# A change to a kernel

A Trainium2 kernel in raw Bass. Each change is traced through the code before it is run; then its result is given, and at the end why.

## The inputs

From the reference program:

~~~python
kernel_name = 'mk_xattn_ffn_d1_seqx_r8_f1d4cc'
~~~

The reference program's inputs, by name, type and shape:

~~~text
x: float32 [16, 64, 512]
ctx_4096: float32 [16, 64, 512]
fside_Bx32xSxS2_0: float32 [16, 32, 64, 64]
mask_BxSxS2_bk0: bool [16, 64, 64]
L0_xattn_Wq: float32 [512, 4096]
L0_xattn_Wk: float32 [512, 4096]
L0_xattn_Wv: float32 [512, 4096]
L0_xattn_Wo: float32 [4096, 512]
L0_ffn_base_W: float32 [512, 512]
L0_ffn_base_b: float32 [512]
L0_ffn_router_W: float32 [15, 512]
L0_ffn_router_b: float32 [15]
L0_ffn_A: float32 [8, 16, 512]
L0_ffn_B: float32 [8, 512, 16]
L0_ffn_expert_map: int32 [15]
~~~

## The kernel

This version passes the check below. Parts that the changes do not touch are left out, as marked.

~~~python
from contextlib import ExitStack
import concourse.bass as bass
from concourse import mybir
F32 = mybir.dt.float32
F32R = mybir.dt.float32r
U32 = mybir.dt.uint32
U8 = mybir.dt.uint8
I32 = mybir.dt.int32
ALU = mybir.AluOpType
ACT = mybir.ActivationFunctionType
AX = mybir.AxisListType
P = 128
B, S, D, H, DH = 16, 64, 512, 32, 128
T = B * S
NT = T // P
DC = D // P
# ... lines 17 to 31 left out
NV, NK, NQ = 16, 16, 16
# ... lines 33 to 35 left out
QA = NV + NK
QB = QA + 1
def is_q(n):
    return n == Q0 or n > QA
def block_of_q(m):
    return QA + m if m else Q0
# ... lines 42 to 49 left out
for n_ in range(3, QA + 1):
    ORDER += [(n_, 1), (n_ - 1, 3), (n_, 2), (n_ - 1, 4), (n_, 6), (n_, 7), (n_, 5)]
ORDER += [(QA, 3), (QB, 1), (QA, 4), (QB, 2), (QB, 6), (QB, 7), (QB, 5), (QB + 1, 1), (QB, 3), (QB, 4)]
# ... lines 53 to 65 left out
def xattn_ffn(nc, x, ctx_in, bias_in, mask_in, Wq, Wk, Wv, Wo, base_W, base_b, router_W, router_b,
# ... lines 67 to 69 left out
    out_d = out.rearrange("(a c) s d -> (c s) a d", c=2)
# ... lines 71 to 81 left out
    x_hbm = nc.dram_tensor("x_hbm", (NT, P, D), F32).ap()
    w_hbm = nc.dram_tensor("w_hbm", (NFW, P, D), F32).ap()
    p_hbm = nc.dram_tensor("p_hbm", (H, P, NB * S), F32).ap()
    with ExitStack() as stack:
# ... lines 86 to 95 left out
        wo = [[at(f"wo_{part}{i}", R0 + 32768 + 8192 * i + 4096 * n, [P, 2, D], F32R)
# ... lines 97 to 99 left out
        a_raw = at("a_raw", R0 + 18432, [P, D])
        r_raw = at("r_raw", R0 + 20480, [32, D])
        a_back, r_back, b_back = w_stage[1], w_stage[2], w_stage[0]
        bw_raw = at("bw_raw", R0 + 24576, [P, DC, D])
        r0 = R0 + 49152
        bb = at("bb", r0, [P, D])
# ... lines 106 to 129 left out
        fw = [at("fw_hi_", R1 + 32768, [P, DC, D], F32R), at("fw_lo_", R1 + 40960, [P, DC, D], F32R)]
# ... lines 131 to 134 left out
        bt = [at("bt_hi", R2 + 8192, [P, D], F32R), at("bt_lo", R2 + 10240, [P, D], F32R)]
        R3 = 129024
        ctx = at("ctx", R3, [P, NT, D])
        y = at("y", R3, [P, NT, D])
# ... lines 139 to 154 left out
        xn = at("xn", R5 + 4096, [P, 2, D])
# ... lines 156 to 158 left out
        wo_raw = at("wo_raw", R5 + 12288, [P, 2, D])
# ... lines 160 to 163 left out
        xn2 = at("xn2", R6, [P, NX, D])
        hwT_hi = at("hwT_hi", R6 + 8192, [P, 2, P], F32R)
        hwT_lo = at("hwT_lo", R6 + 8192 + 1024, [P, 2, P], F32R)
# ... lines 167 to 190 left out
        pF = [pY[0], pY[1], pP[0], pP[1]]
# ... lines 192 to 222 left out
        put = [[sem(f"put{i}_{n}") for n in range(4)] for i in range(2)]
        stored = sem("stored")
# ... lines 225 to 246 left out
        o_full, o_hi, o_lo = sem("o_full"), sem("o_hi"), sem("o_lo")
# ... lines 248 to 253 left out
        yb_made, f_full, out_made = sem("yb_made"), sem("f_full"), sem("out_made")
        block = stack.enter_context(nc.Block())
        def ffn_weight(n, part):
# ... lines 257 to 263 left out
            else:
                dst, src = bt[part][:, :].rearrange("p (c m) -> p c m", c=DC), b_back[:, :, :]
# ... lines 266 to 270 left out
        def raw_block(w, r, c):
            raw, width = raw_of(w)
            return raw[:, 2 * r:2 * r + 2, c * width:(c + 1) * width]
# ... lines 274 to 299 left out
        def wait_piece(eng, n, i):
            if not is_q(n):
                if n >= 2:
                    eng.wait_ge(put[n % 2][i], 16 * (n // 2))
            elif n > QA:
                eng.wait_ge(s_full, 2 * (n - QA) - 1 + i % 2)
# ... lines 306 to 324 left out
        def _(sp):
# ... lines 326 to 334 left out
            def load_wk(w):
# ... lines 336 to 339 left out
                src, m = (wq_d, max(n - QA, 0)) if is_q(n) else (wk_d, min(n - NV, NK - 1))
# ... lines 341 to 365 left out
            def load_v(i):
                sp.dma_start((v if i else v0)[:, :, :], v_hbm[i // 2, :, :, i % 2 * 2 * DH:(i % 2 + 1) * 2 * DH]
                             .rearrange("t p n -> p t n")).then_inc(ld_v, 16)
# ... lines 369 to 371 left out
            def load_p(h):
                sp.wait_ge(put_p[h % 2], 16 * (h // 2))
                sp.wait_ge(o_full, 2 * (h - 1))
# ... lines 375 to 395 left out
            def store(n, i, made_):
# ... lines 397 to 401 left out
                sp.dma_start(dst, stage[n % 2][i][:, :]).then_inc(put[n % 2][i], 16)
            load_ctx(0)
            load_wv0(0, 0)
            load_ctx(1)
            load_wv0(1, 0)
            load_ctx(4)
            load_wv0(0, 1)
            load_ctx(5)
            load_wv0(1, 1)
            for t in (2, 3):
                load_ctx(t)
                load_ctx(t + 4)
            for n in range(QA):
                if n == Q0:
                    for i in range(4):
                        sp.wait_ge(put[1][i], 16 * (Q0 // 2))
                        sp.wait_ge(put[0][i], 16 * (NV // 2 + 1))
                    load_k(0)
                if 0 < n:
                    store(n - 1, 1, c12_made)
                if NV <= n:
                    load_wk(n - 10)
                if 17 <= n < 29 and n % 3 == 2:
                    x_out((n - 17) // 3)
                if n != Q0:
                    store(n, 0, c11_made)
                if 0 < n:
                    store(n - 1, 2, c21_made)
                if 17 <= n < 29 and n % 3 == 2:
                    x_back((n - 17) // 3)
                if n != Q0:
                    store(n, 3, c22_made)
                if n in (0, 4, 8):
                    load_wv(n // 4 + 1)
                if n == 6:
                    for t in range(NT):
                        sp.wait_ge(turned, 8)
                        sp.dma_start(y[:, t, :], x_d[:, t, :]).then_inc(ld_x[t], 16)
                if n == 7:
                    for f in range(2):
                        for i in range(2):
                            sp.dma_start(mask8[64 * f:64 * f + 64, i::2, :], mask_d[f, i]).then_inc(ld_mask, 16)
                if n in (9, 10):
                    sp.wait_ge(prod, DONE[0, 7])
                    load_wk(n - 5)
                if n == 20:
                    load_wo(0)
                if n in (28, 29):
                    sp.wait_ge(as_lo, 8)
                    load_bias(n - 28)
            load_wk(QA - 10)
            store(QA, 0, c11_made)
            sp.wait_ge(s_full, 2)
            load_k(1)
            for h in (2, 3):
                sp.wait_ge(s_read, h - 1)
                load_bias(h)
            store(QA, 3, c22_made)
            store(QA, 1, c12_made)
            sp.wait_ge(prod, DONE[QA, 4])
            load_v(0)
            store(QA, 2, c21_made)
            load_wk(QA - 9)
# ... lines 465 to 470 stand in the diff
                    for s in range(2):
                        sp.wait_ge(s_read, 2 * i + 3 + s)
# ... lines 473 to 483 stand in the diff
                    store_p(h + 1)
                    load_p(h)
                    load_p(h + 1)
                if i + 2 < NP:
                    sp.wait_ge(wo_l, i + 2)
                    load_wo(i + 2)
                if i == 1:
                    sp.dma_start(bw_raw[:, :, :], bw_d).then_inc(ld_ffn, 16)
                    sp.dma_start(rb[:, :], router_b.partition_broadcast(P)).then_inc(ld_small, 16)
                    sp.dma_start(mapi[:, :], emap.partition_broadcast(P)).then_inc(ld_small, 16)
                if 4 <= i < 8:
                    load_w(i - 4)
                if 3 <= i < 7:
                    store_w(i - 3)
                if 5 <= i < 9:
                    load_b(i - 5)
                if i == 7:
                    sp.dma_start(a_raw[:, :], a_d).then_inc(ld_a, 16)
                    sp.wait_ge(r_clear, 1)
                    sp.dma_start(r_raw[0:NR, :], router_W).then_inc(ld_a, 16)
                if 9 <= i < 12:
                    load_w(i - 5)
                if 8 <= i < 11:
                    store_w(i - 4)
                if i == 12:
# ... lines 509 to 517 stand in the diff
            pool.wait_ge(made0, 1)
            nc.gpsimd.affine_select(out=ident[:, :], in_=ident[:, :], compare_op=ALU.not_equal, fill=1.0,
                                    base=0, pattern=[[-1, P]], channel_multiplier=1).then_inc(made, 1)
            nc.gpsimd.memset(mhalf[:, :], -0.5).then_inc(made0, 1)
            pool.wait_ge(made0, 2)
            def rstd_of(n):
                pool.wait_ge(ve_made, n + 1)
                b = n % NX
                nc.gpsimd.tensor_tensor(rstd[:, b:b + 1], ve[:, b:b + 1], mhalf[:, :], ALU.pow).then_inc(rstd_made, 1)
            def sums_of_b(w):
                tw = tw_of(w)
                wait_raw(pool, w)
                if w == 4:
                    for slot in TW:
                        pool.wait_ge(w_lo[slot], 4)
                pool.wait_ge(w_lo[3], w)
                nc.gpsimd.tensor_tensor(tw[:, 0, :, :], raw_block(w, 1, 1), raw_block(w, 0, 1), ALU.subtract
                                        ).then_inc(tw_made, 1)
                pool.wait_ge(w_lo[2], w)
                pool.wait_ge(tw_made, 4 * w + 1)
                nc.gpsimd.tensor_tensor(tw[:, 1, :, :], tw[:, 0, :, :], raw_block(w, 0, 0), ALU.add
                                        ).then_inc(tw_made, 1)
                pool.wait_ge(w_lo[4], w)
                nc.gpsimd.tensor_tensor(tw[:, 2, :, :], raw_block(w, 0, 1), raw_block(w, 0, 0), ALU.subtract
                                        ).then_inc(tw_made, 1)
                pool.wait_ge(w_lo[6], w)
                pool.wait_ge(tw_made, 4 * w + 2)
                nc.gpsimd.tensor_tensor(tw[:, 3, :, :], raw_block(w, 1, 0), tw[:, 1, :, :], ALU.subtract
                                        ).then_inc(tw_made, 1)
            def add_mask(h):
                pool.wait_ge(ld_bias[h % 2], 64 * (h // 2 + 1))
                b = bias[h % 2]
                nc.gpsimd.tensor_tensor(b[:, :, :], b[:, :, :], madd[:, :, :], ALU.add).then_inc(bias_made, 1)
            for n in range(QA + 1):
                if n in (1, 5, 9):
                    sums_of_b(n // 4 + 1)
                if n >= NV - 1:
                    sums_of_b(wset(n + 1))
                if n == Q0 - 1:
                    pool.wait_ge(mask_made, 1)
                    add_mask(0)
                    add_mask(1)
                if 15 <= n < 27 and n % 3 == 0:
                    rstd_of((n - 15) // 3 * 2)
                    rstd_of((n - 15) // 3 * 2 + 1)
            for i in range(NP):
                if i + 22 < NSET:
                    sums_of_b(i + 22)
                if i + 1 < NP:
                    add_mask(2 * i + 2)
                    add_mask(2 * i + 3)
                if i == 6:
                    pool.wait_ge(put_w, 48)
                    nc.gpsimd.memset(r_raw[:, :], 0.0).then_inc(r_clear, 1)
            pool.wait_ge(ld_small, 48)
            for t in range(NT):
                b = t % NX
                if t >= NX:
                    pool.wait_ge(xn2_made, t - NX + 1)
                rstd_of(NT + t)
                pool.wait_ge(rstd_made, NT + t + 1)
                nc.gpsimd.tensor_scalar(shift[:, b:b + 1], mv[:, b, 0:1], rstd[:, b:b + 1], -1.0, ALU.mult,
                                        ALU.mult).then_inc(shift_made, 1)
        @block.scalar
        def _(act):
# ... lines 583 to 677 left out
            for n in range(3, QA):
# ... lines 679 to 713 left out
            def o_high(h, n):
                i, s = h // 2, h % 2
                act.wait_ge(o_full, 2 * h + n + 1)
# ... lines 717 to 735 left out
            n, w, late = QA, next_set(QA), late_set(QA)
            w2 = next_set(QB)
# ... lines 738 to 755 left out
            higher(w2, 0)
            copy_u(QB)
            exp(1, 1)
            higher(w2, 1)
            higher(w2, 2)
            copy_v(QB)
            higher(w2, 3)
            higher(w2, 4)
# ... lines 764 to 766 left out
            higher(w2, 5)
            higher(w2, 6)
# ... lines 769 to 771 left out
            for i in range(NP - 2):
                n = QA + 2 + i
# ... lines 774 to 835 left out
            for t in range(NT):
                act.wait_ge(hwT_full, t + 1)
                nc.scalar.copy(hwT_hi[:, t % 2, :], pTurn[t % 2][:, 0:P]).then_inc(hwT_h, 1)
        @block.vector
        def _(dve):
            def lower(dst, src, hi, done):
                nc.vector.tensor_tensor(dst, src, hi.bitcast(F32), ALU.subtract).then_inc(done, 1)
            def lower_w(w, slot):
                dve.wait_ge(w_hi[slot], w + 1)
                lower(w_part(w, 1)[:, slot, :, :], w_source(w, slot), w_part(w, 0)[:, slot, :, :], w_lo[slot])
            def make_c11(n):
# ... lines 847 to 849 left out
                nc.vector.tensor_tensor(piece(n, 0), y_bank(n)[:, :], c1_s[:, :], ALU.add).then_inc(c11_made, 1)
            def make_c22(n):
# ... lines 852 to 854 left out
                nc.vector.tensor_tensor(piece(n, 3), y_bank(n)[:, :], v_s[:, :], ALU.add).then_inc(c22_made, 1)
            def make_c21(n):
                dve.wait_ge(prod, DONE[n, 4])
                wait_piece(dve, n, 2)
                nc.vector.tensor_tensor(piece(n, 2), y_bank(n)[:, :], u_s[n % 2][:, :], ALU.add).then_inc(c21_made, 1)
# ... lines 860 to 867 left out
            def sums_of_a(j):
# ... lines 869 to 885 left out
                nc.vector.tensor_tensor(s1, rows_[:, 0:2], rows_[:, 2:4], ALU.add).then_inc(sum_step, 1)
# ... lines 887 to 903 left out
            def plus_eps(n):
                b = n % NX
                nc.vector.tensor_scalar(ve[:, b:b + 1], mv[:, b, 1:2], EPS, None, ALU.add
# ... lines 907 to 943 left out
            def first_t2():
                dve.wait_ge(tw_made, 1)
                nc.vector.tensor_tensor(twv[:, 1, :, :], twv[:, 0, :, :], raw_block(0, 0, 0), ALU.add
# ... lines 947 to 955 left out
            lower_w(0, 0)
            first_low(1)
            lower_w(0, 1)
# ... lines 959 to 966 left out
            lower_w(0, 5)
            sums_of_a(1)
            lower_w(0, 3)
            sums_low(1)
            lower_w(0, 2)
# ... lines 972 to 975 left out
            lower_w(0, 4)
# ... lines 977 to 979 left out
            lower_w(0, 6)
# ... lines 981 to 985 left out
            for n in range(3, QA):
# ... lines 987 to 989 left out
                if w is not None:
                    lower_w(w, 0)
                if late is not None:
                    lower_w(late, 5)
                if n >= NV:
                    make_c11(n)
                if w is not None:
                    lower_w(w, 1)
                make_c21(n - 1)
                if late is not None:
                    lower_w(late, 6)
                if j is not None:
                    sums_of_a(j)
                if w is not None:
                    lower_w(w, 2)
                    lower_w(w, 3)
# ... lines 1006 to 1012 left out
                if w is not None:
                    lower_w(w, 4)
                if n == 15:
                    dve.wait_ge(ld_mask, 64)
                    nc.vector.tensor_scalar(madd[:, :, :], mask8[:, :, :], -NEG, NEG, ALU.mult, ALU.add
# ... lines 1018 to 1036 left out
            def add_tile(pair, t):
# ... lines 1038 to 1040 left out
                nc.vector.tensor_tensor(y[:, t, :], y[:, t, :], y_bank_of(pair, t)[:, :], ALU.add).then_inc(y_added, 1)
            def biased(h):
# ... lines 1043 to 1048 left out
                nc.vector.scalar_tensor_tensor(out=pr[h % 2][:, :, :],
                                               in0=s_bank(h)[:, :].rearrange("p (b k) -> p b k", k=S),
                                               scalar=SCALE, in1=bias[h % 2][:, :, :], op0=ALU.mult,
                                               op1=ALU.add).then_inc(s_read, 1)
# ... lines 1053 to 1080 left out
                    turn_weights(DC, w_stage[0][:, :, :], a_raw[:, :])
                elif i == 9:
                    dve.wait_ge(put_w, 80)
                    turn_weights(DC + 1, w_stage[0][0:32, :, :], r_raw[:, :])
                elif i == 10:
                    dve.wait_ge(put_w, 96)
                    dve.wait_ge(ld_ffn, 16 * (1 + DC))
                    turn_weights(DC + 2, w_stage[0][:, :, :], b_raw[:, :, :].rearrange("p o n -> p (o n)"))
            def weights(h):
                dve.wait_ge(sm_step, 4 * (h // 2) + 4 + (2 * (h % 2) if h // 2 == last_pair else 0))
                nc.vector.tensor_tensor(pr[h % 2][:, :, :], pr[h % 2][:, :, :],
                                        rs[:, h % 2, :].unsqueeze(2).to_broadcast([P, NB, S]),
                                        ALU.mult).then_inc(p_made, 1)
            def turn_blocks(h):
                dve.wait_ge(p_made, h + 1)
                if h >= 4:
                    dve.wait_ge(put_p[h % 2], 16 * (h // 2 - 1))
                nc.vector.transpose(pb[h % 2][:, :, :].rearrange("p a (j q) -> p j a q", q=32),
                                    pr[h % 2][:, :, :].rearrange("p (j a) (k q) -> p j (a k) q", a=2, q=32)
                                    ).then_inc(pb_made, 1)
            def o_low(h, n):
                s = h % 2
                dve.wait_ge(o_hi, 2 * h + n + 1)
                o = oT_of(h // 2)
                lower(of_parity(o[1], s, n), pO_of[s][n][:, :].rearrange("p (t q) -> p t q", q=S),
                      of_parity(o[0], s, n), o_lo)
            def lower_wo(i):
                dve.wait_ge(wo_h, i + 1)
                hi, lo = wo[i % 2]
                lower(lo[:, :, :], wo_raw[:, :, :], hi[:, :, :], wo_l)
            def lower_of(w, slot):
                if w is not None:
                    lower_w(w, slot)
            n, w, late = QA, next_set(QA), late_set(QA)
            w2 = next_set(QB)
            lower_w(w, 0)
            lower_w(late, 5)
            make_c11(n)
            lower_w(w, 1)
            make_c21(n - 1)
            lower_w(late, 6)
            lower_w(w, 2)
            lower_w(w, 3)
            biased(0)
            largest(0)
            biased(1)
            largest(1)
            make_c22(n)
            lower_w(w, 4)
            lower_w(w, 5)
            make_c21(n)
            lower_w(w, 6)
            make_c11(QB)
            lower_w(w2, 0)
            lower_w(w2, 1)
            lower_w(w2, 2)
            invert(0)
            weights(0)
            make_c22(QB)
            weights(1)
            lower_w(w2, 3)
# ... lines 1142 to 1149 stand in the diff
                h = 2 * i
                biased(h + 2)
                largest(h + 2)
                biased(h + 3)
                largest(h + 3)
                o_low(h, 0)
                if i == 0:
                    make_c11(n)
                o_low(h, 1)
                o_low(h + 1, 0)
# ... lines 1160 to 1165 stand in the diff
                    lower_of(w, 1)
                add_tile(i, 0)
                if i == 0:
                    lower_of(w, 1)
                invert(i + 1)
                add_tile(i, 1)
                weights(h + 2)
                turn_blocks(h + 2)
                if i == NP - 3:
                    make_c22(n)
                    add_tile(i, 2)
                    weights(h + 3)
                    turn_blocks(h + 3)
                    add_tile(i, 3)
                    make_c21(n)
                    add_tile(i, 4)
                    break
                add_tile(i, 2)
                weights(h + 3)
                turn_blocks(h + 3)
                add_tile(i, 3)
                lower_of(w, 2)
                make_c22(n)
                lower_of(w, 3)
# ... lines 1190 to 1201 stand in the diff
                    dve.wait_ge(msk, 2)
                    for e in range(E):
                        nc.vector.tensor_scalar(onehot[:, e, :], mapf[:, :], float(e), None, ALU.is_equal
                                                ).then_inc(sel_made, 1)
            i = NP - 2
            h = 2 * i
            biased(h + 2)
            largest(h + 2)
            biased(h + 3)
            largest(h + 3)
            lower_wo(i)
            o_low(h, 0)
            o_low(h, 1)
            add_tile(i - 1, 5)
            o_low(h + 1, 0)
            o_low(h + 1, 1)
            add_tile(i - 1, 6)
            add_tile(i - 1, 7)
            invert_last(h + 2)
            weights(h + 2)
            turn_blocks(h + 2)
            add_tile(i, 0)
            invert_last(h + 3)
            weights(h + 3)
            turn_blocks(h + 3)
            add_tile(i, 1)
            add_tile(i, 2)
            lower_wo(NP - 1)
            add_tile(i, 3)
            split_ffn(0)
            add_tile(i, 4)
            split_ffn(1)
            add_tile(i, 5)
            split_ffn(2)
            add_tile(i, 6)
            o_low(h + 2, 0)
            o_low(h + 2, 1)
            o_low(h + 3, 0)
            o_low(h + 3, 1)
            add_tile(i, 7)
            for part in range(3, NFW):
                split_ffn(part)
            dve.wait_ge(sel_made, E)
            for part in range(2):
                ins = nc.vector.memset(ar[part][:, :, ER + NR:GW].bitcast(U32), 0)
            ins.then_inc(sel_made, 1)
            def chain(ins, n):
                ins.then_inc(r_step, 1)
                dve.wait_ge(r_step, n + 1)
            def two(bank_):
                return bank_[:, :].rearrange("p (t n) -> p t n", t=2)
            def keep(k):
                n = k * RB
                tiles = slice(k * NRB, (k + 1) * NRB)
                dve.wait_ge(g_full, (k + 1) * NRB)
                for i in (2 * k, 2 * k + 1):
                    ins = nc.vector.tensor_tensor(lg[:, 2 * i:2 * i + 2, :], two(pG[i])[:, :, ER:ER + NR],
                                                  rb[:, :].unsqueeze(1).to_broadcast([P, 2, NR]), ALU.add)
                    chain(ins, n + i - 2 * k)
                chain(nc.vector.tensor_reduce(lmax[:, tiles], lg[:, tiles, :], AX.X, ALU.max), n + 2)
                nc.vector.tensor_tensor(lg[:, tiles, :], lg[:, tiles, :],
                                        lmax[:, tiles].unsqueeze(2).to_broadcast([P, NRB, NR]), ALU.subtract
                                        ).then_inc(lg_made, 1)
                dve.wait_ge(ex_made, k + 1)
                chain(nc.vector.tensor_reduce(esum[:, tiles], ex[:, tiles, :], AX.X, ALU.add), n + 3)
                for t in range(k * NRB, (k + 1) * NRB):
                    ins = nc.vector.max(top[:, t, :], ex[:, t, :])
                chain(ins, n + 4)
                nc.vector.reciprocal(rsum[:, tiles], esum[:, tiles]).then_inc(r_step, 1)
                for t in range(k * NRB, (k + 1) * NRB):
                    ins = nc.vector.match_replace(left[:, t, :], top[:, t, :], ex[:, t, :], -1.0)
                chain(ins, n + 6)
                chain(nc.vector.scalar_tensor_tensor(out=kept[:, tiles, :], in0=left[:, tiles, :], scalar=0.0,
                                                     in1=ex[:, tiles, :], op0=ALU.is_lt, op1=ALU.mult), n + 7)
            def weigh(k):
                n = k * RB
                tiles = slice(k * NRB, (k + 1) * NRB)
                chain(nc.vector.tensor_tensor(ew[:, :, :, :], onehot[:, :, :].unsqueeze(1).to_broadcast([P, NRB, E, NR]),
                                              kept[:, tiles, :].unsqueeze(2).to_broadcast([P, NRB, E, NR]),
                                              ALU.mult), n + 8)
                chain(nc.vector.tensor_reduce(we[:, tiles, :], ew[:, :, :, :], AX.X, ALU.add), n + 9)
                chain(nc.vector.tensor_tensor(wn[:, tiles, :], we[:, tiles, :],
                                              rsum[:, tiles].unsqueeze(2).to_broadcast([P, NRB, E]), ALU.mult), n + 10)
                for t in range(k * NRB, (k + 1) * NRB):
                    nc.vector.tensor_tensor(hw[:, t, :].rearrange("p (e r) -> p e r", e=E),
                                            two(pG[t // 2])[:, t % 2, 0:ER].rearrange("p (e r) -> p e r", e=E),
                                            wn[:, t, :].unsqueeze(2).to_broadcast([P, E, R]), ALU.mult
                                            ).then_inc(hw_made, 1)
            add_tile(last_pair, 0)
            for i in range(NT + 3):
                if i < NT:
                    dve.wait_ge(y_added, last_pair * NT + i + 1)
                    sums(NT + i, i)
                    if i + 1 < NT and i > 0:
                        add_tile(last_pair, i + 1)
                    if i >= NX:
                        dve.wait_ge(shift_made, i - NX + 1)
                    moments(NT + i)
                    add_eps(NT + i)
                    if i == 0:
                        add_tile(last_pair, 1)
                if i >= 3:
                    t = i - 3
                    dve.wait_ge(turned_hi, t + 1)
                    cols = slice(t * P, (t + 1) * P)
                    lower(xT_lo[:, :, cols], pTurn[t % 2][:, :].rearrange("p (c t) -> p c t", c=DC),
                          xT_hi[:, :, cols], turned_lo)
            def lower_hw(t):
                dve.wait_ge(hwT_h, t + 1)
                lower(hwT_lo[:, t % 2, :], pTurn[t % 2][:, 0:P], hwT_hi[:, t % 2, :], hwT_l)
            def plus_bb(t):
                nc.vector.tensor_tensor(y[:, t, :], y[:, t, :], bb[:, :], ALU.add).then_inc(yb_made, 1)
            keep(0)
            weigh(0)
            keep(1)
            lower_hw(0)
            lower_hw(1)
            weigh(1)
            dve.wait_ge(xn2_made, NT)
            plus_bb(0)
            for t in range(NT):
                if t + 1 < NT:
# ... lines 1324 to 1330 stand in the diff
        def _(pe):
            def product(bank_, pairs, first=True, last=True, read_between=False):
                terms = [(a[i], b[j]) for a, b in pairs for i, j in ((0, 0), (1, 0), (0, 1))]
                for n, (a, b) in enumerate(terms):
                    mm = nc.tensor.matmul(bank_, a, b, start=first and n == 0, stop=last and n == len(terms) - 1,
                                          skip_group_check=read_between)
                return mm
            def of_slots(j, slot, w):
                cols, hi, lo = tile_cols(j), w_part(w, 0), w_part(w, 1)
                return [((co_hi[:, slot, c, cols], co_lo[:, slot, c, cols]), (hi[:, slot, c, :], lo[:, slot, c, :]))
                        for c in range(2)]
            def times(n, p):
                w, slot = wset(n), SLOT[p]
                pe.wait_ge(w_lo[slot], w + 1)
                if n < 4 or n in (7, Q0):
                    j = 7 if n == Q0 else n % 7
                    if 2 <= slot <= 5:
                        pe.wait_ge(as_lo, SUM_ORDER.index(j) + 1)
                    else:
                        pe.wait_ge(a6_lo if slot == 6 else a01_lo, j + 1)
                if p in (1, 2):
                    before = n - 1 if n > QB + 1 else n - 2
                    if n == QB:
                        pe.wait_ge(s_read, p)
                    elif n == 2:
                        pe.wait_ge(c12_made if p == 1 else c22_made, 1)
                    elif before >= 0:
                        pe.wait_ge(c12_made if p == 1 else c21_made, before + 1)
                else:
                    pe.wait_ge({6: c1_made, 7: c11_made, 5: u_made, 3: v_made, 4: c22_made}[p],
                               n + 1 if p in (7, 4) else n)
                hi, lo = w_part(w, 0), w_part(w, 1)
                if n < NV:
                    pairs = of_slots(tokens_of(n), slot, w)
                else:
                    ah, al = (xo_hi, xo_lo) if is_q(n) else (co_hi, co_lo)
                    pairs = [((hi[:, slot, c, :], lo[:, slot, c, :]), (ah[:, slot, c, :], al[:, slot, c, :]))
                             for c in range(2)]
                dst = (x_bank if p in (1, 6, 5, 3) else y_bank)(n)
                product(dst[:, :], pairs, first=p in (1, 2, 7), last=p in (2, 3, 4), read_between=True).then_inc(prod, 1)
            def turn(src, dst):
                for c in range(DC):
                    mm = nc.tensor.transpose(dst[:, c * P:(c + 1) * P], src[:, c * P:(c + 1) * P], ident[:, :])
                mm.then_inc(turned, 1)
            def turn_ctx(t, dst):
                pe.wait_ge(ld_ctx[t], 16)
                turn(ctx[:, t, :], dst)
            def turn_pair(j):
                if j == 2:
                    pe.wait_ge(kept0_made, 2)
                else:
                    pe.wait_ge(a6_lo, j - 1)
                turn_ctx(j, first_turn(j))
                turn_ctx(j + 4, second_turn(j))
            def warm_up(count, n=P, bank_=pY[1]):
                for _ in range(count):
                    nc.tensor.transpose(bank_[0:n, 0:n], ident[0:n, 0:n], ident[0:n, 0:n])
            pe.wait_ge(made, 1)
            cols0 = tile_cols(0)
            a21_b12 = [((a21[0][:, c, :], a21[1][:, c, :]), (b12[0][:, c, :], b12[1][:, c, :])) for c in range(2)]
            a11_b12 = [((co_hi[:, 0, c, cols0], co_lo[:, 0, c, cols0]), (b12[0][:, c, :], b12[1][:, c, :]))
# ... lines 1392 to 1406 left out
            product(pP[0][:, :], of_slots(0, 0, 0), last=False)
            times(1, 1)
            turn_ctx(4, second_turn(0))
            pe.wait_ge(w_lo[1], 1)
            product(pP[0][:, :], of_slots(0, 1, 0), first=False).then_inc(prod, 1)
            times(1, 2)
            turn_ctx(5, second_turn(1))
            pe.wait_ge(a21_l, 1)
            product(pP[1][:, :], a21_b11, last=False)
            pe.wait_ge(a6_lo, 1)
            product(pP[1][:, :], a22_b21, first=False).then_inc(prod, 1)
            pe.wait_ge(c11_made, 1)
            pe.wait_ge(b12_l, 1)
            product(pP[0][:, :], a11_b12, last=False)
            pe.wait_ge(w_lo[5], 1)
            product(pP[0][:, :], a12_b22, first=False).then_inc(prod, 1)
            pe.wait_ge(c21_made, 1)
            product(pP[1][:, :], a21_b12, last=False)
            product(pP[1][:, :], a22_b22, first=False).then_inc(prod, 1)
            turn_pair(2)
            times(1, 6)
            times(1, 7)
            times(2, 1)
            times(1, 5)
            times(2, 2)
            times(1, 3)
            times(2, 6)
            warm_up(46, 32, first_turn(3))
            turn_pair(3)
            times(2, 7)
            times(1, 4)
            times(2, 5)
            for n in range(3, QA):
                times(n, 1)
                times(n - 1, 3)
                times(n, 2)
                times(n - 1, 4)
                times(n, 6)
                times(n, 7)
                times(n, 5)
# ... lines 1447 to 1476 left out
            def times_v(h):
# ... lines 1478 to 1481 left out
                    pe.wait_ge(o_lo, 4 * (h // 2))
                    pe.wait_ge(ld_p[s], 64 * (h // 2))
                else:
                    pe.wait_ge(t_made, h + 1)
                for t in range(NT):
                    for d in range(2):
                        for i in range(2):
                            rows = slice(64 * i, 64 * i + 64)
                            o = pO_of[s][i][64 * d:64 * d + 64, t * S:(t + 1) * S]
                            if by_blocks(h):
                                p = pT[s][rows, :, :].rearrange("p (f g t) (u q) -> p f g t u q", f=2, g=2, u=2)[
                                    :, t % 2, :, t // 4, t // 2 % 2, :]
                                o = o.rearrange("p (g q) -> p g q", g=2)
                            else:
                                p = pT[s][rows, t, :]
                            mm = nc.tensor.matmul(o, (v if h >= 2 else v0)[rows, t, s * DH + 64 * d:s * DH + 64 * d + 64],
                                                  p, start=True, stop=True)
                            if t == NT - 1 and d == 1:
                                mm.then_inc(o_full, 1)
            def times_wo(pair, t, heads=(0, 1)):
                if pair < last_pair:
                    if t == 0:
                        pe.wait_ge(wo_l, pair + 1)
                        pe.wait_ge(o_lo, 4 * (pair + 1))
                    if t < 2:
                        pe.wait_ge(s_read, 2 * pair + (3 + t if pair < last_pair - 1 else 4))
                    elif pair == last_pair - 1:
                        pe.wait_ge(y_added, pair * NT + t - 3)
                    elif pair < last_pair - 2 or t != 6:
                        pe.wait_ge(y_added, pair * NT + t - 1)
                dst = y_bank_of(pair, t)
                cols = slice(t * P, (t + 1) * P)
                o, w = oT_of(pair), wo[pair % 2]
                mm = product(dst[:, :], [((o[0][:, i, cols], o[1][:, i, cols]), (w[0][:, i, :], w[1][:, i, :]))
                                         for i in heads], first=heads[0] == 0, last=heads[-1] == 1)
                if heads[-1] == 1:
                    mm.then_inc(y_full, 1)
            n = QA
            times(n, 1)
            times(n - 1, 3)
            times(n, 2)
            times(n - 1, 4)
            for p in (6, 7, 5):
                times(n, p)
            scores(0)
            scores(1)
            times(n, 3)
            times(QB, 1)
            times(n, 4)
            for p in (2, 6, 7, 5):
                times(QB, p)
            times(QB + 1, 1)
            times(QB, 3)
            times(QB, 4)
            for i in range(NP - 2):
                n = QA + 2 + i
                h = 2 * i
                if i == 0:
                    turn_p(h)
                    turn_p(h + 1)
                scores(h + 2)
# ... lines 1543 to 1548 stand in the diff
                times_wo(i, 0)
                times_wo(i, 1)
                times(n, 5)
                times_wo(i, 2)
                if i < NP - 3:
                    times_wo(i, 3)
                    times(n, 3)
                    times_wo(i, 4)
                    times_wo(i, 5)
                    times(n, 4)
                    times_wo(i, 6)
                    times_wo(i, 7)
                else:
                    times(n, 3)
                    times_wo(i, 3)
                    times(n, 4)
                    times_wo(i, 4)
            i = NP - 2
            h = 2 * i
            scores(h + 2)
            scores(h + 3)
            times_v(h)
            times_v(h + 1)
            for t in range(5, NT):
                times_wo(i - 1, t)
            for t in range(NT - 1):
                times_wo(i, t)
            times_v(h + 2)
            times_v(h + 3)
            times_wo(i, NT - 1)
            def turn_last(t):
                pe.wait_ge(xn2_made, t + 1)
                if t >= 2:
                    pe.wait_ge(turned_lo, t - 1)
                turn(xn2[:, t % NX, :], pTurn[t % 2])
            def xt_parts(t):
                cols = slice(t * P, (t + 1) * P)
                return [(xT_hi[:, c, cols], xT_lo[:, c, cols]) for c in range(DC)]
            def h_and_logits(t):
                pe.wait_ge(turned_lo, t + 1)
                if t == 0:
                    pe.wait_ge(fw_lo, NFW)
                    pe.wait_ge(sel_made, E + 1)
                product(pG[t // 2][:, t % 2 * ARW:t % 2 * ARW + GW],
                        [(xt, (ar[0][:, c, 0:GW], ar[1][:, c, 0:GW])) for c, xt in enumerate(xt_parts(t))]
                        ).then_inc(g_full, 1)
            def base(t):
                if t >= 4:
                    pe.wait_ge(out_made, t - 3)
                elif t >= 2:
                    pe.wait_ge(hw_made, NRB)
                product(pF[t % 4][:, :], [(xt, (fw[0][:, c, :], fw[1][:, c, :])) for c, xt in enumerate(xt_parts(t))],
                        last=False)
            def turn_hw(t):
                pe.wait_ge(hw_made, t + 1)
                if t >= 2:
                    pe.wait_ge(hwT_l, t - 1)
                nc.tensor.transpose(pTurn[t % 2][:, 0:P], hw[:, t, :], ident[:, :]).then_inc(hwT_full, 1)
            def lora(t):
                pe.wait_ge(hwT_l, t + 1)
                product(pF[t % 4][:, :], [((hwT_hi[:, t % 2, :], hwT_lo[:, t % 2, :]), (bt[0][:, :], bt[1][:, :]))],
                        first=False).then_inc(f_full, 1)
            pe.wait_ge(wo_l, last_pair + 1)
            pe.wait_ge(o_lo, 2 * H - 2)
            pe.wait_ge(y_added, last_pair * NT - 2)
            for t in range(4):
                times_wo(last_pair, t, heads=(0,))
            pe.wait_ge(o_lo, 2 * H)
            for t in range(4):
                times_wo(last_pair, t, heads=(1,))
            for i in range(4, NT + 7):
                if i < NT:
                    pe.wait_ge(y_added, last_pair * NT + (i - 3))
                    times_wo(last_pair, i)
                if 5 <= i < NT + 5:
                    turn_last(i - 5)
                if i >= 7:
                    h_and_logits(i - 7)
                    if i == NT + 2:
                        pe.wait_ge(y_added, (last_pair + 1) * NT)
            base(0)
            base(1)
            turn_hw(0)
            turn_hw(1)
            base(2)
            lora(0)
            for t in range(2, NT - 2):
                turn_hw(t)
                base(t + 1)
                lora(t - 1)
            turn_hw(NT - 2)
            lora(NT - 3)
            turn_hw(NT - 1)
            base(NT - 1)
            lora(NT - 2)
            lora(NT - 1)
_INS = ["x", "ctx_4096", "fside_Bx32xSxS2_0", "mask_BxSxS2_bk0", "L0_xattn_Wq", "L0_xattn_Wk", "L0_xattn_Wv",
        "L0_xattn_Wo", "L0_ffn_base_W", "L0_ffn_base_b", "L0_ffn_router_W", "L0_ffn_router_b", "L0_ffn_A",
        "L0_ffn_B", "L0_ffn_expert_map"]
def kernel(**inputs):
    import numpy as _np
    import concourse.bacc as _bacc
    from concourse import mybir as _mybir
    from concourse.bass_utils import run_bass_kernel_spmd as _run
    nc = _bacc.Bacc("TRN2", target_bir_lowering=False, num_devices=1)
    arrays, args = {}, []
    for name in _INS:
        a = _np.ascontiguousarray(inputs[name])
        arrays[f"in_{name}"] = a
        args.append(nc.dram_tensor(f"in_{name}", a.shape, _mybir.dt.from_np(a.dtype), kind="ExternalInput").ap())
    out = nc.dram_tensor("out_0", (B, S, D), _mybir.dt.float32, kind="ExternalOutput").ap()
    xattn_ffn(nc, *args, out)
    r = _run(nc, [arrays], core_ids=[0])
    return r.results[0]["out_0"]
~~~

## The check

Each version is built for the chip and then run in the instruction-level simulator with its race detector on. The run must end, and the outputs must be finite and agree with the reference within bounds. A version can fail by a data race, a semaphore race, a deadlock, NaN or inf, wrong values, a read of memory that it has not written, or a refusal by the build. The simulator fills memory that was never written with NaN and refuses most reads of bytes that still belong to an earlier tile.

## Change 1, to the kernel above

~~~diff
--- before.py
+++ after.py
@@ -465,6 +465,11 @@
             sp.wait_ge(wo_l, 1)
             load_wo(1)
             for i in range(NP - 1):
+                sp.wait_ge(o_full, 4 * (i + 1))
+                if i == 0:
+                    for n in range(4):
+                        sp.wait_ge(put[0][n], 16 * (QA // 2 + 1))
+                load_v(i + 1)
                 if i + 2 < NP:
                     sp.wait_ge(s_full, 2 * i + 4)
                     load_k(i + 2)
@@ -473,11 +478,6 @@
                         load_bias(2 * i + 4 + s)
                 if i + 24 < NSET:
                     load_wk(i + 24)
-                sp.wait_ge(o_full, 4 * (i + 1))
-                if i == 0:
-                    for n in range(4):
-                        sp.wait_ge(put[0][n], 16 * (QA // 2 + 1))
-                load_v(i + 1)
                 h = 2 * i + 2
                 if by_blocks(h):
                     store_p(h)
@@ -509,9 +509,11 @@
                     sp.wait_ge(wt_made, NFW)
                     sp.dma_start(bb[:, :], base_b.partition_broadcast(P)).then_inc(ld_small, 16)
             for t in range(NT):
-                sp.wait_ge(out_made, t + 1)
-                sp.dma_start(out_d[:, t, :], y[:, t, :]).then_inc(stored, 16)
-            sp.wait_ge(stored, 16 * NT)
+                width = D // 2 if t == NT - 1 else D
+                for c in range(0, D, width):
+                    sp.wait_ge(out_made, t + 1 + c // width)
+                    sp.dma_start(out_d[:, t, c:c + width], y[:, t, c:c + width]).then_inc(stored, 16)
+            sp.wait_ge(stored, 16 * (NT + 1))
         @block.gpsimd
         def _(pool):
             nc.gpsimd.memset(ident[:, :], 0.0).then_inc(made0, 1)
@@ -1142,8 +1144,6 @@
             lower_w(w2, 4)
             make_c21(QB)
             lower_wo(0)
-            lower_w(w2, 5)
-            lower_w(w2, 6)
             for i in range(NP - 2):
                 n = QA + 2 + i
                 w = next_set(n)
@@ -1160,6 +1160,9 @@
                 if i:
                     make_c11(n)
                 o_low(h + 1, 1)
+                if i == 0:
+                    lower_w(w2, 5)
+                    lower_w(w2, 6)
                 lower_of(w, 0)
                 prepare_ffn(i)
                 if i:
@@ -1190,12 +1193,15 @@
                 lower_of(w, 4)
                 add_tile(i, 4)
                 lower_of(w, 5)
-                lower_wo(i + 1)
+                if i:
+                    lower_wo(i + 1)
                 add_tile(i, 5)
                 make_c21(n)
                 add_tile(i, 6)
                 lower_of(w, 6)
                 add_tile(i, 7)
+                if i == 0:
+                    lower_wo(i + 1)
                 if i == 3:
                     dve.wait_ge(ld_small, 32)
                     nc.vector.tensor_copy(mapf[:, :], mapi[:, :]).then_inc(msk, 1)
@@ -1324,7 +1330,10 @@
                     plus_bb(t + 1)
                 dve.wait_ge(f_full, t + 1)
                 dve.wait_ge(yb_made, t + 1)
-                nc.vector.tensor_tensor(y[:, t, :], y[:, t, :], pF[t % 4][:, :], ALU.add).then_inc(out_made, 1)
+                width = D // 2 if t == NT - 1 else D
+                for c in range(0, D, width):
+                    nc.vector.tensor_tensor(y[:, t, c:c + width], y[:, t, c:c + width], pF[t % 4][:, c:c + width],
+                                            ALU.add).then_inc(out_made, 1)
                 if t + 2 < NT:
                     lower_hw(t + 2)
         @block.tensor
@@ -1543,6 +1552,8 @@
                 scores(h + 3)
                 times_v(h)
                 products = [1, 2, 6, 7] if i else [2, 6, 7]
+                if i % 4 == 3 or i % 4 == 0 and i:
+                    times(n, products.pop(0))
                 times_v(h + 1)
                 for p in products:
                     times(n, p)
~~~

### Trace

1. The hunks, in order.
   - SP: in the `NP - 1` loop the `o_full` wait, the i == 0 `put[0]` waits and `load_v(i + 1)` move ahead of `load_k`, `load_bias` and `load_wk`.
   - SP tail: the last tile of `y` is stored as two halves; the final count on `stored` becomes 16 * (NT + 1).
   - DVE: `lower_w(w2, 5)` and `lower_w(w2, 6)` move from before the loop to trip 0, after `o_low(h + 1, 1)`.
   - DVE: `lower_wo(1)` moves behind `add_tile(0, 7)`; other trips keep their place.
   - DVE tail: the last add of `pF[3]` into `y[:, 7]` is split in two, each raising `out_made`.
   - PE: on trips 3, 4, 7, 8, 11, 12 the first product is issued between `times_v(h)` and `times_v(h + 1)`.

2. Does `load_v(i + 1)` overwrite values still being read? For i >= 1 the buffer is `v`, read by `times_v(2i)` and `times_v(2i+1)`. Each `times_v` raises `o_full` twice, so 4(i+1) is reached only when head 2i+1 is done: 4 at i=0, 32 at i=7, 60 at i=14. The wait travelled with the load. At i=0 `v` is a first use (head 0 and 1 read `v0`), and the `put[0][n]` waits for 16 * 17 = 272 travelled too. Blocks 0, 2, ..., 32 give 17 stores per piece, and the four stores of QA are issued before the loop, so 272 is reached.

3. Did the load lean on the waits it overtook? `s_full >= 2i+4` follows from `o_full`, because the queue on PE runs `scores(h + 3)` before `times_v(h)`, and matmuls complete in program order by the Trainium skill's page on TensorE. The `s_read` waits guard the `bias` buffers and stay with `load_bias`. The address of `v` and the waits inside `load_wk` are left out, so an alias there cannot be checked; the printed `put[0]` waits match a stage-buffer reuse (4 pieces of 2 KiB against 8 * 256 * 4 = 8 KiB).

4. Can SP now block what PE needs to reach `o_full` 4(i+1)? Trip 0: `scores(2)` and `scores(3)` use k(1), loaded before the loop; biases 2 and 3 are loaded before it as well. Trip 1 on SP waits for 8, and `scores(4)` needs k(2), which SP issued in trip 0. In general `load_k(i + 2)` and `load_bias(2i+4)` of trip i serve PE and DVE trip i+1, and `load_p` for heads 2i+2 and 2i+3 also serves trip i+1. The last trip, i=14, waits for 60, from `times_v(29)`, issued by PE with data of SP trip 13. No cycle follows.

5. Weight loads: `load_wk(i + 24)`. From the DVE order `next_set` runs one block ahead. Taking K block 16 as set 4, which `load_wk(n - 10)` and `sums_of_b(i + 22)` fit, block 34+i uses set 22+i. DVE trip i lowers set 23+i. Set 23 comes from `load_wk(QA - 9)`, set 24 from SP trip 0 and is wanted in DVE trip 1. The delay until `o_full` 4 leaves that feasible.

6. Are slots 5 and 6 of `w2` (set 22) wanted before their new place? Pool's four differences and their waits on `w_lo[3]`, `[2]`, `[4]`, `[6]` put products 7, 6, 5, 4 on slots 3, 2, 4, 6; product 3 takes slot 5. `SLOT` itself is left out, but the late sets lower 5 and 6 for products 3 and 4, consistent with this. PE runs `times(34, 1)` before the loop, then 2, 6, 7, 5 in trip 0, and `times(n, 3)` only after `times_wo(0, 3)`. DVE reaches the two lowerings after `o_low(1, 1)`, which needs `times_v(1)` only. PE's intermediate `times_wo(0, 2)` wants `y_added >= 1`, from `add_tile(0, 0)`, just after them. The chain is open.

7. What else waited for these lowerings? Pool's `sums_of_b(22)` wants `w_lo` at 22, already given by set 21. `sums_of_b(23)` in Pool trip 1 wants `w_lo[6] >= 23`, now met in DVE trip 0; DVE wants that set's slot 6 only at `lower_of(w, 6)` near the trip's end. Pool's earlier sums for set 23 ask for slots 3, 2 and 4, lowered before the loop or before trip 0. Bias 2 and 3 masks precede this in Pool's queue, so `biased(2)` is not held. Where ACT takes `higher` of set 23 slot 6 relative to `o_high(1, 1)` is left out.

8. `lower_wo(1)` after `add_tile(0, 7)`. SP trip 0 now sits at `wait_ge(wo_l, 2)` until DVE ends trip 0. SP has already issued k(2), bias 4 and 5, `load_wk(24)` and any `load_p` by then. `add_tile(0, 7)` needs `times_wo(0, 7)`, which needs `wo_l >= 1` and `y_added`, nothing from SP trip 0 past that wait. PE wants `wo_l >= 2` at `times_wo(1, 0)`. `lower_wo(2)` stays in trip 1 behind it, so `wo_l` counts in the same order. `wo_raw` is refilled only after `wo_l` 2.

9. The early product on PE, trip 3: n = 37, `products` = [1, 2, 6, 7], so `times(37, 1)` goes first and 2, 6, 7 remain. `product` order in `prod` is unchanged, as `times_v` raises `o_full` instead; `DONE` holds. It waits for `w_lo[0]` of set 25, lowered in DVE trip 2, and `c12_made >= 37`, block 36, whose product 3 is in PE trip 2. Could ACT make c12 of block 36 only after `o_high` of head 7? That would close a cycle with `times_v(7)`. Those ACT lines are left out. Product 3 stands midway through PE trip 2, and the companion `make_c21(n)` is made in the same trip, which gives no ground for the cycle.

10. Banks for that product: does `x_bank` collide with `pO_of`? The wait `before = n - 1` past QB+1 shows one x bank in use, and the group opens with `first=True` there. `times_v(h + 1)` writes `pO_of[1]`. All are TensorE writes in queue order; the clearing of written-bits is per bank. Before the change the same x bank held products while later ones were unread. The printed text does not list bank addresses; eight banks fit as one x, one y, two score and four O banks.

11. Tail. DVE t=7: c=0 raises `out_made` to 8, c=256 to 9. SP waits `7 + 1 + c // width`: 8, then 9. Each half is stored after its own add. Nine stores give 144 = 16 * 9. `base` asks at most `out_made >= 4`. Each add reads one PSUM operand and one SBUF operand, fp32 and 1 KiB offset, legal; halves are disjoint, so the first store and second add do not overlap. The `stored` wait is for the full total.

12. Weighing: no printed line yields a fault. The riskiest new access is the first `load_v(1)` into `v`, closed by `sp.wait_ge(put[0][n], 16 * (QA // 2 + 1))` together with `o_full`. The remaining exposure is a deadlock through ACT's unseen order around `c12_made` or slot 6. The forecast is a pass.

Verdict before the run: it passes the check (chance of passing: 83 in 100).

### Result

The version passed the check.

## Why change 1 passed

A near version failed with a data race:

~~~text
PsumBankConflict: PSUM bank conflict (core 0): DVE READ(pP1) and the earlier PE WRITE(pP1) both use PSUM bank 1, partitions 0-31, and nothing orders them: the earlier instruction is PE instruction #4717 and engine DVE is only synchronized with PE instructions through #4714.
Prior Instruction I-11812 :  PE Matmult out=[dt.float32@pP1_set+256:[[512, 128], [1, 256]]] in=[dt.float32r@bt_lo_96_set+256:[[512, 128], [1, 256]], dt.float32r@hwT_hi_137_set+128:[[256, 128], [1, 128]]] start_tensor_calc=False stop_tensor_calc=True tile_size=(128, 128) tile_position=(0, 0)  update:S[f_full]++1
[cut]
~~~

From that version to this one:

~~~diff
--- before.py
+++ after.py
@@ -1329,8 +1329,8 @@
                 if t + 1 < NT:
                     plus_bb(t + 1)
+                dve.wait_ge(f_full, t + 1)
                 dve.wait_ge(yb_made, t + 1)
                 width = D // 2 if t == NT - 1 else D
                 for c in range(0, D, width):
-                    dve.wait_ge(f_full, t + 1 + c // width)
                     nc.vector.tensor_tensor(y[:, t, c:c + width], y[:, t, c:c + width], pF[t % 4][:, c:c + width],
                                             ALU.add).then_inc(out_made, 1)
@@ -1618,9 +1618,6 @@
             def lora(t):
                 pe.wait_ge(hwT_l, t + 1)
-                width = D // 2 if t == NT - 1 else D
-                for c in range(0, D, width):
-                    product(pF[t % 4][:, c:c + width], [((hwT_hi[:, t % 2, :], hwT_lo[:, t % 2, :]),
-                                                         (bt[0][:, c:c + width], bt[1][:, c:c + width]))],
-                            first=False, read_between=width < D).then_inc(f_full, 1)
+                product(pF[t % 4][:, :], [((hwT_hi[:, t % 2, :], hwT_lo[:, t % 2, :]), (bt[0][:, :], bt[1][:, :]))],
+                        first=False).then_inc(f_full, 1)
             pe.wait_ge(wo_l, last_pair + 1)
             pe.wait_ge(o_lo, 2 * H - 2)
~~~

The weakest place is the split last add. At t = 7 both halves read `pF[7 % 4]`, which is `pP[1]`, one PSUM bank. `lora(7)` writes the whole bank with one `product` of three matmuls and raises `f_full` only on the last. DVE executes `dve.wait_ge(f_full, t + 1)`, here 8, before the column loop, so both reads follow every write.

The near version split `lora(7)` too and put `dve.wait_ge(f_full, t + 1 + c // width)` inside the loop. The first half's add could start at 8 while PE wrote the second half. The message shows this: PE #4717 writes `pP1_set+256`, the second half, with `update:S[f_full]++1`, while DVE is ordered only through #4714. Three matmuls per product make #4714 the last of the first half and #4717 the last of the second; the DVE reader is likely the c = 0 add.

The deciding rule is in the message and in the Trainium skill's PSUM page: two engines need order per bank and quadrant, even on disjoint columns. By that page the near version would be a collision hazard on trn2 as well; not run there.

The trace in hindsight. The forecast was right, but step 11, where the tail closes, calls the halves "disjoint" and names neither `f_full` nor `lora`. Disjoint columns do not separate accesses to one bank; the single wait for 8 does.

Step 6 is false in "needs `times_v(1)` only": `o_low(1, 1)` also waits for ACT's `o_hi` at 4, and `make_c11(n)` stands before it in DVE's queue.

Step 10's bank list is a guess; `pF` prints two `pY` and two `pP` banks. Step 5's set numbering, step 6's slots, and the ACT order in steps 7 and 9 rest on left-out lines. The pass settles, for the simulator, the doubts about deadlock and about an alias of `v`.

To carry over. When an add out of PSUM is split by columns, check that the wait before the first piece covers every TensorE write to that bank in the quadrants the piece reads, not only the columns the piece reads, unless TensorE itself waits for that piece before the write.
